# A change to a kernel

A Trainium2 kernel in raw Bass. Each change is traced through the code before it is run; then its result is given, and at the end why.

## The inputs

From the reference program:

~~~python
kernel_name = 'mk_perceiver_d2_seqx_r8_1d320a'
~~~

The reference program's inputs, by name, type and shape:

~~~text
x: float32 [64, 64, 128]
ctx_1024: float32 [64, 128, 128]
mask_BxS2_bf1: bool [64, 128]
L0_xattn_Wq: float32 [128, 128]
L0_xattn_bq: float32 [128]
L0_xattn_Wk: float32 [128, 128]
L0_xattn_bk: float32 [128]
L0_xattn_Wv: float32 [128, 128]
L0_xattn_bv: float32 [128]
L0_xattn_Wo: float32 [128, 128]
L0_xattn_bo: float32 [128]
L0_attn_Wqkv: float32 [128, 384]
L0_attn_bqkv: float32 [384]
L0_attn_Wg: float32 [128, 341]
L0_attn_bg: float32 [341]
L0_attn_Wu: float32 [128, 341]
L0_attn_bu: float32 [341]
L0_attn_Wd: float32 [341, 128]
L0_attn_bd: float32 [128]
L0_attn_g1: float32 [128]
L0_attn_b1: float32 [128]
L0_attn_g2: float32 [128]
L0_attn_b2: float32 [128]
L0_ffn_gate_w: float32 [16, 128]
L0_ffn_w_gate_up: float32 [16, 128, 128]
L0_ffn_w_down: float32 [16, 64, 128]
L0_ffn_shared_w_gate: float32 [352, 128]
L0_ffn_shared_w_up: float32 [352, 128]
L0_ffn_shared_w_down: float32 [128, 352]
L0_ffn_shared_gate_w: float32 [1, 128]
L1_xattn_Wq: float32 [128, 128]
L1_xattn_bq: float32 [128]
L1_xattn_Wk: float32 [128, 128]
L1_xattn_bk: float32 [128]
L1_xattn_Wv: float32 [128, 128]
L1_xattn_bv: float32 [128]
L1_xattn_Wo: float32 [128, 128]
L1_xattn_bo: float32 [128]
L1_ffn_Wg: float32 [128, 8]
L1_ffn_Ws1: float32 [128, 256]
L1_ffn_Ws3: float32 [128, 256]
L1_ffn_Ws2: float32 [256, 128]
L1_ffn_We1: float32 [8, 128, 256]
L1_ffn_We3: float32 [8, 128, 256]
L1_ffn_We2: float32 [8, 256, 128]
~~~

## The kernel

This version passes the check below. Parts that the changes do not touch are left out, as marked.

~~~python
from contextlib import ExitStack, contextmanager
import numpy as np
import concourse.bass as bass
from concourse import mybir
F32 = mybir.dt.float32
F32R = mybir.dt.float32r
BF16 = mybir.dt.bfloat16
U8 = mybir.dt.uint8
ALU = mybir.AluOpType
ACT = mybir.ActivationFunctionType
AX = mybir.AxisListType
P = 128
B, S, D = 64, 64, 128
SK = 128
H, DH = 16, 8
T = B * S // P
CH = 512
NC = B * S // CH
TPC = CH // P
G, J = 4, 4
# ... lines 21 to 24 left out
def head_constants():
    sel = np.zeros((P, G, 4, P), np.float32)
    for g in range(G):
        for which, blocks in enumerate(((0, 1), (2, 3), (0, 2), (1, 3))):
            for r in blocks:
# ... lines 30 to 35 left out
    for row in range(P):
        mask4[row, row % W32 // DH] = 1.0
    return sel.reshape(P, -1), selm.reshape(64, -1), mask4
def spread_constants(experts_of_block):
    m = np.zeros((P, len(experts_of_block), P), np.float32)
    for f, row in enumerate(experts_of_block):
        for col, e in enumerate(row):
# ... lines 43 to 49 stand in the diff
def after(eng, sem, count):
    if not isinstance(count, int) or count > 0:
        eng.wait_ge(sem, count)
def in_pairs(eng, n, step, peel=1):
    for p in range(peel):
        step(2 * p, 0)
        step(2 * p + 1, 1)
# ... lines 57 to 70 left out
def span(start, n):
    return slice(start, start + n) if isinstance(start, int) else bass.ds(start, n)
def cols(ap, at, n):
# ... lines 74 to 77 left out
def f32(ap):
    return ap.bitcast(F32)
class Mem:
    def __init__(self, nc, stack, name):
        self.nc, self.stack, self.name, self.sems = nc, stack, name, []
    def sb(self, name, shape, dt=F32):
        return self.stack.enter_context(self.nc.sbuf_tensor(f"{self.name}_{name}", shape, dt))
    def ps(self, name, shape, dt=F32):
        return self.stack.enter_context(self.nc.psum_tensor(f"{self.name}_{name}", shape, dt))
    def sem(self, name):
        s = self.nc.alloc_semaphore(f"{self.name}_{name}")
        self.sems.append(s)
        return s
# ... lines 91 to 97 left out
def layernorm(nc, name, src, eps, ident, xnT=None, nat=None, gain=None, shift=None, add_to=None):
    with phase(nc, name) as m:
# ... lines 100 to 107 left out
        stats_done, aggr_done = m.sem("stats_done"), m.sem("aggr_done")
        power_set, ve_ready, rstd_ready = m.sem("power_set"), m.sem("ve_ready"), m.sem("rstd_ready")
        shifts_ready, normed, scaled, xn_ready = (m.sem("shifts_ready"), m.sem("normed"), m.sem("scaled"),
                                                  m.sem("xn_ready"))
        turned, added = m.sem("turned"), m.sem("added")
# ... lines 113 to 116 left out
        with nc.Block() as block:
            @block.vector
            def _(dve):
                def shift_of(k):
                    dve.wait_ge(rstd_ready, k + 1)
                    dve.scalar_tensor_tensor(out=shifts[:, tiles(k)], in0=meanvar[:, tiles(k), 0], scalar=-1.0,
                                             in1=rstd[:, tiles(k)], op0=ALU.mult, op1=ALU.mult).then_inc(shifts_ready, 1)
                def scale(k):
                    dve.wait_ge(normed, k + 1)
                    dve.tensor_tensor(xn(k), xn(k), cols(gain[:, :], 1, TPC), ALU.mult).then_inc(scaled, 1)
# ... lines 127 to 132 left out
                def evacuate(k):
                    dve.wait_ge(turned, k + 1)
# ... lines 135 to 175 left out
            if xnT is not None:
                @block.tensor
                def _(pe):
                    for k in range(NC):
# ... lines 180 to 182 left out
                        op.then_inc(turned, 1)
def load(nc, name, pairs):
    with phase(nc, name) as m:
        loaded = m.sem("loaded")
        with nc.Block() as block:
            @block.sync
            def _(sp):
                for dst, src in pairs[0::2]:
                    sp.dma_start(dst, src).then_inc(loaded, 16)
                sp.wait_ge(loaded, 16 * len(pairs))
            @block.scalar
            def _(act):
                for dst, src in pairs[1::2]:
                    act.dma_start(dst, src).then_inc(loaded, 16)
def transpose_all(nc, name, jobs, ident):
    with phase(nc, name) as m:
        bank = m.ps("bank", [P, 2, TPC, P])
        turned, evacuated = m.sem("turned"), m.sem("evacuated")
        groups = [jobs[i:i + TPC] for i in range(0, len(jobs), TPC)]
        with nc.Block() as block:
            @block.tensor
            def _(pe):
                for n, group in enumerate(groups):
# ... lines 206 to 209 left out
                    op.then_inc(turned, 1)
            @block.vector
            def _(dve):
                for n, group in enumerate(groups):
                    dve.wait_ge(turned, n + 1)
                    for i, (dst, src) in enumerate(group):
                        p, q = src.shape
                        dve.tensor_copy(dst, bank[0:q, n % 2, i, 0:p]).then_inc(evacuated, 1)
def split(nc, name, jobs):
    with phase(nc, name) as m:
        hi_done = m.sem("hi_done")
        with nc.Block() as block:
            @block.vector
            def _(dve):
                for n, (hi, lo, a) in enumerate(jobs):
                    dve.tensor_copy(hi, a).then_inc(hi_done, 1)
                for n, (hi, lo, a) in enumerate(jobs):
                    if lo is not None:
                        dve.wait_ge(hi_done, n + 1)
                        dve.tensor_tensor(lo, a, f32(hi), ALU.subtract)
def keys_values(nc, name, ctx, Kh, Kl, V, WkT, WvT, bk, bv_all, ident, mask=None):
    n = B * SK // CH
    per = CH // SK
    with phase(nc, name) as m:
        ctx_nat = m.sb("ctx_nat", [P, 2, per, D])
        ctxT = m.sb("ctxT", [P, 2, CH])
        keep = m.sb("keep", [P, 2, CH], U8)
        y = m.sb("y", [P, 2, CH])
        bank_t, bank_k, bank_v = m.ps("bank_t", [P, 2, CH]), m.ps("bank_k", [P, 2, CH]), m.ps("bank_v", [P, 2, CH])
# ... lines 239 to 262 stand in the diff
                    op.then_inc(turned, 1)
                def chunk(c, par):
                    if not (isinstance(c, int) and c + 1 >= n):
                        turn(c + 1, 1 - par)
                    pe.wait_ge(ctxT_ready, c + 1)
                    after(pe, y_ready, c - 1)
                    pe.matmul(bank_k[:, par, :], WkT[:, :], ctxT[:, par, :], start=True, stop=True).then_inc(k_done, 1)
                    after(pe, v_stored, c - 1)
                    for i in range(per):
# ... lines 272 to 274 left out
                turn(0, 0)
                in_pairs(pe, n, chunk)
            @block.scalar
            def _(act):
                def chunk(c, par):
                    act.wait_ge(turned, c + 1)
                    after(act, v_done, c - 1)
                    act.activation(ctxT[:, par, :], bank_t[:, par, :], ACT.Copy).then_inc(ctxT_ready, 1)
                    if not (isinstance(c, int) and c == 0):
                        high(c - 1, 1 - par)
                def high(c, par):
                    act.wait_ge(y_ready, c + 1)
                    act.activation(Kh[:, span(c * CH, CH)], y[:, par, :], ACT.Copy).then_inc(hi_ready, 1)
                in_pairs(act, n, chunk)
                high(n - 1, 1)
            @block.vector
            def _(dve):
                def chunk(c, par):
                    dve.wait_ge(k_done, c + 1)
# ... lines 294 to 300 stand in the diff
                        dve.tensor_scalar(y[:, par, :], bank_k[:, par, :], bk[:, 0:1], None, ALU.add).then_inc(y_ready, 1)
                    dve.wait_ge(v_done, c + 1)
                    dve.tensor_tensor(V[:, span(c * per, per), :],
                                      bank_v[:, par, :].rearrange("p (i d) -> p i d", d=D),
                                      cols(bv_all[:, :], 1, per), ALU.add).then_inc(v_stored, 1)
                    if not (isinstance(c, int) and c == 0):
                        low(c - 1, 1 - par)
                def low(c, par):
                    dve.wait_ge(hi_ready, c + 1)
                    dve.tensor_tensor(Kl[:, span(c * CH, CH)], y[:, par, :], f32(Kh[:, span(c * CH, CH)]),
                                      ALU.subtract).then_inc(lo_ready, 1)
                in_pairs(dve, n, chunk)
                low(n - 1, 1)
def half(c, par):
    return (c - par) // 2 + 1
def queries(nc, name, xnT, Qh, Ql, WqT, bq):
    with phase(nc, name) as m:
        bank = m.ps("bank", [P, 2, CH])
        y = m.sb("y", [P, 2, CH])
        q_done, y_ready, hi_ready, lo_ready = m.sem("q_done"), m.sem("y_ready"), m.sem("hi_ready"), m.sem("lo_ready")
        with nc.Block() as block:
# ... lines 322 to 329 left out
            def _(act):
                def chunk(k, par):
                    act.wait_ge(q_done, k + 1)
                    after(act, lo_ready, k - 1)
                    act.activation(y[:, par, :], bank[:, par, :], ACT.Identity, bias=bq[:, 0:1]).then_inc(y_ready, 1)
                in_pairs(act, NC, chunk)
            @block.vector
            def _(dve):
                def chunk(k, par):
                    dve.wait_ge(y_ready, k + 1)
                    dve.tensor_copy(Qh[:, span(k * CH, CH)], y[:, par, :]).then_inc(hi_ready, 1)
                    dve.wait_ge(hi_ready, k + 1)
                    dve.tensor_tensor(Ql[:, span(k * CH, CH)], y[:, par, :], f32(Qh[:, span(k * CH, CH)]),
                                      ALU.subtract).then_inc(lo_ready, 1)
                in_pairs(dve, NC, chunk)
def attention(nc, name, Kh, Kl, V, Qh, Ql, AT, con, nk, scale, den_eps=None, mask=None, mask_bias=None):
# ... lines 346 to 350 left out
    ident, sel, selm, mask4 = con["ident"], con["sel"], con["selm"], con["mask4"]
    with phase(nc, name) as m:
# ... lines 353 to 365 left out
        ps_o = m.ps("ps_o", [P, 2, J, S])
        ps_t = m.ps("ps_t", [P, P])
        k_done, q_done, k_copied, q_copied = m.sem("k_done"), m.sem("q_done"), m.sem("k_copied"), m.sem("q_copied")
        mp_done, mx_done, mneg_ready = m.sem("mp_done"), m.sem("mx_done"), m.sem("mneg_ready")
        mt_done, mt_hi, mt_ready = m.sem("mt_done"), m.sem("mt_hi"), m.sem("mt_ready")
        st_done, addm_done, exp_done = m.sem("st_done"), m.sem("addm_done"), m.sem("exp_done")
        pv_done, own_ready, summed = m.sem("pv_done"), m.sem("own_ready"), m.sem("summed")
        eps_added, inverted, at_ready = m.sem("eps_added"), m.sem("inverted"), m.sem("at_ready")
        v_copied, set_up = m.sem("v_copied"), m.sem("set_up")
        if mask is not None:
# ... lines 376 to 378 left out
            mask_in, mrow_ready = [m.sem("mask_in0"), m.sem("mask_in1")], m.sem("mrow_ready")
# ... lines 380 to 387 left out
        with nc.Block() as block:
            @block.tensor
            def _(pe):
# ... lines 391 to 420 left out
                def unit(u, i, e):
                    pe.wait_ge(mneg_ready, u + 1)
                    pe.transpose(ps_t[:, :], mneg[:, i % 2, :], ident[:, :]).then_inc(mt_done, 1)
# ... lines 424 to 456 left out
                pe.wait_ge(set_up, 3 if own else 4 if mask is not None else 2)
# ... lines 458 to 465 left out
            def _(act):
# ... lines 467 to 471 left out
                def spread(u, i, e):
# ... lines 473 to 478 left out
                def load_mask(u, i):
                    after(act, mrow_ready, u - 1)
                    act.dma_start(mrow8[:, i % 2], mask[span(u, 1), :]).then_inc(mask_in[i % 2], 16)
                def unit(u, i, e):
# ... lines 483 to 490 left out
                    if mask_bias is not None:
                        act.activation(out, src, ACT.Exp, scale=scale, bias=mask_bias[:, span(u, 1)]).then_inc(exp_done, 1)
# ... lines 493 to 529 left out
            def _(dve):
                def mask_row(u, i):
                    dve.wait_ge(mask_in[i % 2], half(u, i % 2) * 16)
                    after(dve, mp_done, u - 1)
                    dve.tensor_scalar(mrow[0:1, i % 2], mrow8[:, i % 2], -MASKED_UNSCALED, MASKED_UNSCALED,
                                      ALU.mult, ALU.add).then_inc(mrow_ready, 1)
# ... lines 536 to 538 left out
                def negate(u, i):
                    dve.wait_ge(mx_done, u + 1)
                    after(dve, mt_done, u - 1)
                    dve.tensor_scalar(mneg[:, i % 2, 0:64].rearrange("p (a b) -> p a b", a=2)[:, :, 0:PAIRS],
                                      cols(mx[:, i % 2], 1, 2), -1.0, None, ALU.mult).then_inc(mneg_ready, 1)
                def minus_max_hi(u, i):
                    dve.wait_ge(mt_done, u + 1)
                    after(dve, addm_done, u - 1)
                    dve.tensor_copy(mt2[:, i % 2], ps_t[0:64, :]).then_inc(mt_hi, 1)
# ... lines 548 to 592 left out
                dve.wait_ge(set_up, 4 if mask is not None else 2)
# ... lines 594 to 605 left out
def project_add(nc, name, AT, x, ident, WT=None, bias=None):
    with phase(nc, name) as m:
        bank, bank_t = m.ps("bank", [P, 2, CH]), m.ps("bank_t", [P, 2, TPC, D])
        y = m.sb("y", [P, 2, CH])
        projected, y_ready, turned, added = m.sem("projected"), m.sem("y_ready"), m.sem("turned"), m.sem("added")
        with nc.Block() as block:
            @block.tensor
            def _(pe):
                def chunk(k, par):
# ... lines 615 to 618 left out
                    pe.wait_ge(y_ready, k + 1)
# ... lines 620 to 622 left out
                    op.then_inc(turned, 1)
                in_pairs(pe, NC, chunk)
            @block.scalar
            def _(act):
                def chunk(k, par):
                    after(act, turned, k - 1)
                    if WT is not None:
                        act.wait_ge(projected, k + 1)
                        act.activation(y[:, par, :], bank[:, par, :], ACT.Identity, bias=bias[:, 0:1]).then_inc(y_ready, 1)
                    else:
                        act.activation(y[:, par, :], AT[:, span(k * CH, CH)], ACT.Copy).then_inc(y_ready, 1)
                in_pairs(act, NC, chunk)
            @block.vector
            def _(dve):
                def chunk(k, par):
                    dve.wait_ge(turned, k + 1)
# ... lines 639 to 641 left out
def route(nc, name, xnT, gateT, E, combT, ident, sigmoid_gate, shared_gate):
    EX = E + 1 if shared_gate else E
    LOW, HIT = -3.0e38, 3.2e38
    with phase(nc, name) as m:
# ... lines 646 to 657 left out
        logits_done, lT_ready, turned, L_ready = m.sem("logits_done"), m.sem("lT_ready"), m.sem("turned"), m.sem("L_ready")
        step, act_step, best_done, marked_done = m.sem("step"), m.sem("act_step"), m.sem("best_done"), m.sem("marked_done")
        prepared, comb_ready, c_turned, c_hi, c_lo = (m.sem("prepared"), m.sem("comb_ready"), m.sem("c_turned"),
                                                      m.sem("c_hi"), m.sem("c_lo"))
        with nc.Block() as block:
# ... lines 663 to 668 left out
            def _(pe):
                def chunk(k, par):
# ... lines 671 to 677 left out
                    op.then_inc(turned, 1)
# ... lines 679 to 686 left out
            def _(act):
                def chunk(k, par):
                    act.wait_ge(logits_done, k + 1)
                    after(act, turned, k - 1)
                    act.activation(lT[:, par, :], bank[:, par, :], ACT.Copy).then_inc(lT_ready, 1)
                in_pairs(act, NC, chunk)
                if sigmoid_gate:
                    act.wait_ge(L_ready, NC)
# ... lines 695 to 701 left out
            def _(dve):
# ... lines 703 to 708 left out
                def chunk(k, par):
                    dve.wait_ge(turned, k + 1)
                    dve.tensor_copy(L[:, span(k * TPC, TPC), :], bank_t[:, par, :, 0:EX]).then_inc(L_ready, 1)
                in_pairs(dve, NC, chunk)
                dve.wait_ge(L_ready, NC)
# ... lines 714 to 742 left out
                chain(dve.scalar_tensor_tensor(out=marked[:, :, 0:E], in0=marked[:, :, 0:E], scalar=HIT,
                                               in1=numerators, op0=ALU.is_equal, op1=ALU.mult))
                chained()
                for at in (0, 32):
                    dve.tensor_tensor(C[:, :, at:at + E], marked[:, :, 0:E], den[:, :, 0:1].broadcast_to([P, T, E]),
                                      ALU.mult).then_inc(comb_ready, 1)
# ... lines 749 to 753 left out
                    dve.tensor_copy(C[:, :, 0:64].rearrange("p t (a e) -> p t a e", a=2)[:, :, :, E:EX],
                                    cols(e1[:, :, E:EX], 2, 2)).then_inc(comb_ready, 1)
                for k in range(NC):
                    dve.wait_ge(c_turned, k + 1)
                    out = combT[:, span(k * CH, CH)]
                    dve.tensor_copy(out, bank_c[:, k % 2, :]).then_inc(c_hi, 1)
                    dve.wait_ge(c_hi, k + 1)
# ... lines 761 to 785 stand in the diff
                        pe.wait_ge(x_ready, k + 1)
                    after(pe, sg_ready, n - 1)
                    for w, xs, start in ((gh, Xh, True), (gl, Xh, False), (gh, Xl, False)):
                        op = pe.matmul(ps_g[0:r, b, :], w, xs[:, par, :], start=start, stop=not start and xs is Xl)
                    op.then_inc(g_done, 1)
                    after(pe, hm_ready, n - 1)
# ... lines 792 to 832 stand in the diff
                        if bg is None:
                            op = act.activation(sg[0:r, b, :], ps_g[0:r, b, :], ACT.Silu)
# ... lines 835 to 851 stand in the diff
                def halves(k, par):
                    after(dve, u_done, (k - 1) * F)
                    src = xnT[:, span(k * CH, CH)]
# ... lines 855 to 891 stand in the diff
                    dve.scalar_tensor_tensor(out=xs, in0=ps_t[:, :, :], scalar=out_scale, in1=xs,
# ... lines 893 to 898 stand in the diff
        tT = m.sb("tT", [P, 2, P])
        qa, qb, qe, qp = (m.sb(s, [P, 2, P]) for s in ("qa", "qb", "qe", "qp"))
        kv = m.sb("kv", [P, 2, 2 * D + 1])
        ka, ke, kp = (m.sb(s, [P, 2, D]) for s in ("ka", "ke", "kp"))
        state = m.sb("state", [P, 2, 2, D + 1])
        den = m.sb("den", [P, 2, 1])
        ps_q, ps_kv = m.ps("ps_q", [P, 2, 512]), m.ps("ps_kv", [P, 2, 512])
        ps_s, ps_n = m.ps("ps_s", [P, 2, 512]), m.ps("ps_n", [P, 2, 512])
        set_up, tT_ready, qkv_done = m.sem("set_up"), m.sem("tT_ready"), m.sem("qkv_done")
        q_min, q_max, kv_read, k_min = m.sem("q_min"), m.sem("q_max"), m.sem("kv_read"), m.sem("k_min")
        exp_done, features, state_done = m.sem("exp_done"), m.sem("features"), m.sem("state_done")
        state_ready, num_done, den_step, x1_ready = (m.sem("state_ready"), m.sem("num_done"), m.sem("den_step"),
                                                     m.sem("x1_ready"))
        with nc.Block() as block:
            @block.gpsimd
            def _(pool):
                pool.memset(kv[:, :, 2 * D:], 1.0).then_inc(set_up, 1)
                def tile(t, par):
                    after(pool, qkv_done, t - 1)
                    pool.wait_ge(set_up, 1)
                    pool.tensor_copy(tT[:, par, :], xnT[:, span(t * P, P)]).then_inc(tT_ready, 1)
                in_pairs(pool, T, tile)
            @block.tensor
            def _(pe):
# ... lines 923 to 928 left out
                def tile(t, par):
# ... lines 930 to 933 left out
                    for s in range(2):
                        rows = slice(S * s, S * s + S)
# ... lines 936 to 947 left out
            def _(act):
                def tile(t, par):
# ... lines 950 to 956 left out
                    act.activation(state[:, par, :, :], ps_s[:, :, 0:D + 1], ACT.Copy).then_inc(state_ready, 1)
                in_pairs(act, T, tile)
            @block.vector
            def _(dve):
# ... lines 961 to 978 left out
                def divide(t, par):
# ... lines 980 to 984 left out
                    dve.scalar_tensor_tensor(out=x1[:, t, :], in0=ps_n[:, par, 0:D], scalar=den[:, par, 0:1],
                                             in1=xn[:, t, :], op0=ALU.mult, op1=ALU.add).then_inc(x1_ready, 1)
# ... lines 987 to 994 left out
def centre(nc, name, xnT, hi, lo):
    with phase(nc, name) as m:
        mean = m.sb("mean", [P, B])
        y = m.sb("y", [P, 2, CH])
        per = CH // S
        step, summed, y_ready, hi_ready, lo_ready = (m.sem("step"), m.sem("summed"), m.sem("y_ready"),
                                                     m.sem("hi_ready"), m.sem("lo_ready"))
        with nc.Block() as block:
            @block.vector
            def _(dve):
# ... lines 1005 to 1008 left out
                dve.wait_ge(summed, NC)
                dve.tensor_scalar(mean[:, :], mean[:, :], 1.0 / S, None, ALU.mult).then_inc(step, 1)
                dve.wait_ge(step, 1)
                for k in range(NC):
                    after(dve, lo_ready, k - 1)
                    yk = y[:, k % 2, :]
                    dve.tensor_tensor(yk.rearrange("p (b s) -> p b s", s=S),
                                      xnT[:, span(k * CH, CH)].rearrange("p (b s) -> p b s", s=S),
                                      cols(mean[:, span(k * per, per)], 2, S), ALU.subtract).then_inc(y_ready, 1)
                    dve.wait_ge(y_ready, k + 1)
                    dve.tensor_copy(hi[:, span(k * CH, CH)], yk).then_inc(hi_ready, 1)
# ... lines 1020 to 1022 left out
def store(nc, name, out, x):
    with phase(nc, name) as m:
        stored = m.sem("stored")
        with nc.Block() as block:
            @block.sync
            def _(sp):
                for k in range(NC):
                    sp.dma_start(out[:, span(k * TPC, TPC), :], x[:, span(k * TPC, TPC), :]).then_inc(stored, 16)
                sp.wait_ge(stored, 16 * NC)
def cross_attention(nc, tag, a, x, con, attn_eps, den_eps, mask=None):
    with ExitStack() as stack:
        def sb(name, shape, dt=F32):
            return stack.enter_context(nc.sbuf_tensor(f"{tag}_{name}", shape, dt))
        WT = {w: sb(f"{w}T", [P, D]) for w in ("Wq", "Wk", "Wv", "Wo")}
        bq, bk, bo, bv_all = sb("bq", [P, 1]), sb("bk", [P, 1]), sb("bo", [P, 1]), sb("bv_all", [P, D])
        mask_bias = sb("mask_bias", [P, B]) if mask is not None else None
        with ExitStack() as early:
            raw = early.enter_context(nc.sbuf_tensor(f"{tag}_raw", [P, 4, D], F32))
            jobs = [(raw[:, i, :], a[f"{tag}_{w}"]) for i, w in enumerate(WT)]
# ... lines 1042 to 1044 left out
            if mask is not None:
                keep8 = early.enter_context(nc.sbuf_tensor(f"{tag}_keep8", [B, SK], U8))
                keep = early.enter_context(nc.sbuf_tensor(f"{tag}_keep", [B, SK], F32))
                jobs += [(keep8[:, :], mask)]
                turns += [(mask_bias[:, :], keep[:, :])]
            load(nc, f"{tag}_load", jobs)
            if mask is not None:
                elementwise(nc, f"{tag}_keep_bias", lambda dve: dve.tensor_scalar(
                    keep[:, :], keep8[:, :], -MASKED, MASKED, ALU.mult, ALU.add))
            transpose_all(nc, f"{tag}_turn", turns, con["ident"])
        xnT = sb("xnT", [P, B * S])
        layernorm(nc, f"{tag}_ln", x, 1e-5, con["ident"], xnT=xnT)
        Kh, Kl = sb("Kh", [P, B * SK], F32R), sb("Kl", [P, B * SK], F32R)
        V = sb("V", [P, B, D])
        keys_values(nc, f"{tag}_kv", a["ctx_1024"], Kh, Kl, V, WT["Wk"], WT["Wv"], bk, bv_all, con["ident"], mask)
        Qh, Ql = sb("Qh", [P, B * S], F32R), sb("Ql", [P, B * S], F32R)
        queries(nc, f"{tag}_q", xnT, Qh, Ql, WT["Wq"], bq)
        attention(nc, f"{tag}_att", Kh, Kl, V, Qh, Ql, xnT, con, SK, float(DH) ** -0.5, den_eps, mask, mask_bias)
        project_add(nc, f"{tag}_out", xnT, x, con["ident"], WT["Wo"], bo)
# ... lines 1064 to 1066 left out
        def _(dve):
            op(dve)
def linear_block(nc, a, x, con):
    pre = "L0_attn_"
    with ExitStack() as stack:
        def sb(name, shape, dt=F32):
            return stack.enter_context(nc.sbuf_tensor(f"la_{name}", shape, dt))
# ... lines 1074 to 1079 stand in the diff
        vecs = {n: sb(n, [P, D]) for n in ("g1", "b1", "g2", "b2")}
        jobs = [(Wqkv[:, :], a[pre + "Wqkv"]), (Wg[:, :], a[pre + "Wg"]), (Wu[:, :], a[pre + "Wu"]),
                (bq[:, :], a[pre + "bqkv"][0:D].unsqueeze(1)),
                (bkv_all[:, :], a[pre + "bqkv"][D:3 * D].unsqueeze(0).broadcast_to([P, 2 * D])),
                (bd[:, :], a[pre + "bd"].unsqueeze(1))]
        for i, r in enumerate(rows):
            at = slice(P * i, P * i + r)
            jobs += [(Wd[0:r, i, :], a[pre + "Wd"][at, :]), (bg[0:r, i:i + 1], a[pre + "bg"][at].unsqueeze(1)),
# ... lines 1088 to 1094 stand in the diff
        layernorm(nc, "la_ln1", x1, 1e-5, con["ident"], xnT=xnT, nat=xn, gain=vecs["g1"], shift=vecs["b1"])
# ... lines 1096 to 1102 stand in the diff
def moe0(nc, a, x, con):
    pre = "L0_ffn_"
    NB = L0_E * L0_F // P
    rows = [P, P, L0_SHARED - 2 * P]
    with ExitStack() as stack:
# ... lines 1108 to 1128 stand in the diff
            for i, r in enumerate(rows):
                at = slice(P * i, P * i + r)
                jobs += [(raw[0:r, i, 0, :], a[pre + "shared_w_gate"][at, :]),
                         (raw[0:r, i, 1, :], a[pre + "shared_w_up"][at, :])]
            elementwise(nc, "m0_zero", lambda dve: dve.memset(gates[:, :], 0.0))
            load(nc, "m0_load", jobs)
            turns = [(gateT[:, :], gates[:, :])]
            for i, r in enumerate(rows):
                at = slice(P * i, P * i + r)
                turns += [(shT[:, 0, at], raw[0:r, i, 0, :]), (shT[:, 1, at], raw[0:r, i, 1, :]),
                          (wd[0:r, NB + i, :], rawd[:, at])]
            transpose_all(nc, "m0_turn", turns, con["ident"])
            pick = wgu[:, :, :].rearrange("p (b e) (s f) -> p s b e f", e=2, s=2)
            jobs = []
            for b in range(NB):
                for s, (hi, lo) in enumerate(((gh, gl), (uh, ul))):
                    jobs.append((hi[:, b, :].rearrange("p (e f) -> p e f", e=2),
                                 lo[:, b, :].rearrange("p (e f) -> p e f", e=2), pick[:, s, b]))
            for s, (hi, lo) in enumerate(((gh, gl), (uh, ul))):
# ... lines 1148 to 1160 stand in the diff
    FB = L1_F // P
    NB = L1_E * FB
    with ExitStack() as stack:
# ... lines 1164 to 1176 stand in the diff
                v = raw[:, :, :].rearrange("p (e b) r -> p e (b r)", b=FB)
                jobs += [(v[:, 0:L1_E, :], a[pre + we].rearrange("e d f -> d e f")), (v[:, L1_E, :], a[pre + ws])]
            jobs += [(wd[:, 0:NB, :], a[pre + "We2"].rearrange("e f d -> (e f) d").rearrange("(b r) d -> r b d", r=P)),
                     (wd[:, NB:, :], a[pre + "Ws2"].rearrange("(b r) d -> r b d", r=P))]
# ... lines 1181 to 1193 stand in the diff
        def sb(name, shape, dt=F32):
            return stack.enter_context(nc.sbuf_tensor(f"sa_{name}", shape, dt))
        xn, xnT, AT = sb("xn", [P, T, D]), sb("xnT", [P, B * S]), sb("AT", [P, B * S])
        hi, lo = sb("hi", [P, B * S], F32R), sb("lo", [P, B * S], F32R)
        layernorm(nc, "sa_ln", x, 1e-5, con["ident"], xnT=xnT, nat=xn)
        centre(nc, "sa_centre", xnT, hi, lo)
        attention(nc, "sa_att", hi, lo, xn, hi, lo, AT, con, S, 1.0)
        project_add(nc, "sa_out", AT, x, con["ident"])
STAGES = 6
def perceiver_kernel(nc, a, out, stages=STAGES):
    x_dram = a["x"].rearrange("b s d -> (b s) d").rearrange("(t p) d -> p t d", p=P)
    out_dram = out.rearrange("b s d -> (b s) d").rearrange("(t p) d -> p t d", p=P)
    with ExitStack() as stack:
        def sb(name, shape, dt=F32):
            return stack.enter_context(nc.sbuf_tensor(name, shape, dt))
        x = sb("x", [P, T, D])
        ident = sb("ident", [P, P])
        mask4 = sb("mask4", [P, J])
        sel, selm = sb("sel", [P, G, 4, P], F32R), sb("selm", [64, PAIRS, P], BF16)
        with nc.sbuf_tensor("sel_raw", [P, G * 4 * P], F32) as sel_raw, \
                nc.sbuf_tensor("selm_raw", [64, PAIRS * P], F32) as selm_raw:
            load(nc, "first", [(x[:, :, :], x_dram), (ident[:, :], a["c_ident"]), (mask4[:, :], a["c_mask4"]),
                               (sel_raw[:, :], a["c_sel"]), (selm_raw[:, :], a["c_selm"])])
            split(nc, "sels", [(sel[:, :, :, :].rearrange("p a b c -> p (a b c)"), None, sel_raw[:, :]),
# ... lines 1218 to 1258 left out
~~~

## The check

Each version is built for the chip and then run in the instruction-level simulator with its race detector on. The run must end, and the outputs must be finite and agree with the reference within bounds. A version can fail by a data race, a semaphore race, a deadlock, NaN or inf, wrong values, a read of memory that it has not written, or a refusal by the build. The simulator fills memory that was never written with NaN and refuses most reads of bytes that still belong to an earlier tile.

## Change 1, to the kernel above

~~~diff
--- before.py
+++ after.py
@@ -43,7 +43,7 @@
             m[e, f, col] = m[32 + e, f, col] = 1.0
     return m.reshape(P, -1)
 L0_E, L0_F, L0_SHARED = 16, 64, 352
-L0_SPREAD = [[2 * f] * 64 + [2 * f + 1] * 64 for f in range(8)] + [[16] * P] * 3
+L0_SPREAD = [[2 * f] * 64 + [2 * f + 1] * 64 for f in range(8)] + [[16] * P]
 L1_E, L1_F = 8, 256
 L1_SPREAD = [[e] * P for e in range(8)]
 L0_H = 341
@@ -239,24 +239,23 @@
         ctx_in = [m.sem("ctx_in0"), m.sem("ctx_in1")]
         turned, ctxT_ready, k_done, v_done = m.sem("turned"), m.sem("ctxT_ready"), m.sem("k_done"), m.sem("v_done")
         y_ready, hi_ready, lo_ready, v_stored = m.sem("y_ready"), m.sem("hi_ready"), m.sem("lo_ready"), m.sem("v_stored")
-        loads = 2 if mask is not None else 1
+        keep_in = [m.sem("keep_in0"), m.sem("keep_in1")]
         with nc.Block() as block:
             @block.sync
             def _(sp):
                 def chunk(c, par):
                     after(sp, turned, c - 1)
-                    if mask is not None:
-                        after(sp, y_ready, c - 1)
                     sp.dma_start(ctx_nat[:, par], ctx[span(c * per, per), :, :].rearrange("b k d -> k b d"))\
                       .then_inc(ctx_in[par], 16)
                     if mask is not None:
+                        after(sp, y_ready, c - 1)
                         rows = mask[span(c * per, per), :].rearrange("b k -> (b k)").unsqueeze(0)
-                        sp.dma_start(keep[:, par], rows.broadcast_to([P, CH])).then_inc(ctx_in[par], 16)
+                        sp.dma_start(keep[:, par], rows.broadcast_to([P, CH])).then_inc(keep_in[par], 16)
                 in_pairs(sp, n, chunk)
             @block.tensor
             def _(pe):
                 def turn(c, par):
-                    pe.wait_ge(ctx_in[par], half(c, par) * 16 * loads)
+                    pe.wait_ge(ctx_in[par], half(c, par) * 16)
                     after(pe, ctxT_ready, c - 1)
                     for i in range(per):
                         op = pe.transpose(bank_t[:, par, P * i:P * i + P], ctx_nat[:, par, i, :], ident[:, :])
@@ -294,7 +293,7 @@
                     after(dve, hi_ready, c - 1)
                     after(dve, lo_ready, c - 1)
                     if mask is not None:
-                        dve.wait_ge(ctx_in[par], half(c, par) * 16 * loads)
+                        dve.wait_ge(keep_in[par], half(c, par) * 16)
                         dve.scalar_tensor_tensor(out=y[:, par, :], in0=bank_k[:, par, :], scalar=bk[:, 0:1],
                                                  in1=keep[:, par, :], op0=ALU.add, op1=ALU.mult).then_inc(y_ready, 1)
                     else:
@@ -761,25 +760,32 @@
                     dve.tensor_tensor(out[32:64], bank_c[32:64, k % 2, :], f32(out)[32:64], ALU.subtract).then_inc(c_lo, 1)
 def gated_ffn(nc, name, xnT, blocks, x, ident, combT=None, out_bias=None, out_scale=1.0):
     F = len(blocks)
-    weighted = [f for f in range(F) if blocks[f][6] is not None]
-    NW = len(weighted)
+    weighted = [f for f in range(F) if blocks[f][7] is not None]
+    makers = [f for f in weighted if f == 0 or blocks[f][7] is not blocks[f - 1][7]]
+    NM = len(makers)
     with phase(nc, name) as m:
         Xh, Xl = m.sb("Xh", [P, 2, CH], F32R), m.sb("Xl", [P, 2, CH], F32R)
-        sg, hm, h = m.sb("sg", [P, 2, CH]), m.sb("hm", [P, 2, CH]), m.sb("h", [P, 2, CH])
-        y = m.sb("y", [P, 2, CH])
+        sg, hm, h = m.sb("sg", [P, 2, CH]), m.sb("hm", [P, CH]), m.sb("h", [P, 2, CH])
+        Hh, Hl = m.sb("Hh", [P, 2, CH], F32R), m.sb("Hl", [P, 2, CH], F32R)
+        y = m.sb("y", [P, CH])
         ps_g, ps_u, ps_w = m.ps("ps_g", [P, 2, CH]), m.ps("ps_u", [P, 2, CH]), m.ps("ps_w", [P, CH])
         ps_o, ps_t = m.ps("ps_o", [P, 2, CH]), m.ps("ps_t", [P, TPC, D])
         xh_ready, x_ready = m.sem("xh_ready"), m.sem("x_ready")
         g_done, u_done, w_done, down_done = m.sem("g_done"), m.sem("u_done"), m.sem("w_done"), m.sem("down_done")
         sg_ready, hm_ready, h_ready = m.sem("sg_ready"), m.sem("hm_ready"), m.sem("h_ready")
+        h_hi, h_lo = m.sem("h_hi"), m.sem("h_lo")
         y_ready, turned, added = m.sem("y_ready"), m.sem("turned"), m.sem("added")
         def slot(f, par):
             return (par * F + f) % 2
+        def before(k, par, f, lag):
+            if f >= lag:
+                return k, par, f - lag
+            return None if isinstance(k, int) and k == 0 else (k - 1, 1 - par, f - lag + F)
         with nc.Block() as block:
             @block.tensor
             def _(pe):
                 def gates(k, par, f):
-                    gh, gl, uh, ul, _, r, spread, _, _ = blocks[f]
+                    gh, gl, uh, ul, _, _, r, _, _, _ = blocks[f]
                     b = slot(f, par)
                     n = k * F + f
                     if f == 0:
@@ -792,41 +798,48 @@
                     for w, xs, start in ((uh, Xh, True), (ul, Xh, False), (uh, Xl, False)):
                         op = pe.matmul(ps_u[0:r, b, :], w, xs[:, par, :], start=start, stop=not start and xs is Xl)
                     op.then_inc(u_done, 1)
-                    if spread is not None:
-                        if f == weighted[0]:
-                            after(pe, h_ready, (k - 1) * F + weighted[-1] + 1)
-                        else:
-                            after(pe, h_ready, n)
-                        pe.matmul(ps_w[0:r, :], spread[:, 0:r], combT[:, span(k * CH, CH)], start=True, stop=True)\
-                          .then_inc(w_done, 1)
+                def weights(k, f):
+                    if f == makers[0]:
+                        after(pe, h_ready, (k - 1) * F + weighted[-1] + 1)
+                    else:
+                        after(pe, h_ready, k * F + f)
+                    pe.matmul(ps_w[:, :], blocks[f][7], combT[:, span(k * CH, CH)], start=True, stop=True)\
+                      .then_inc(w_done, 1)
                 def down(k, par, f):
-                    _, _, _, _, wd, r, _, _, _ = blocks[f]
+                    _, _, _, _, dh, dl, r, _, _, _ = blocks[f]
+                    b = slot(f, par)
                     if f == 0:
                         after(pe, y_ready, k - 1)
-                    pe.wait_ge(h_ready, k * F + f + 1)
-                    pe.matmul(ps_o[:, par, :], wd, h[0:r, slot(f, par), :], start=f == 0, stop=f == F - 1)\
+                    pe.wait_ge(h_lo, k * F + f + 1)
+                    pe.matmul(ps_o[:, par, :], dh, Hh[0:r, b, :], start=f == 0, stop=False)
+                    pe.matmul(ps_o[:, par, :], dl, Hh[0:r, b, :], start=False, stop=False)
+                    pe.matmul(ps_o[:, par, :], dh, Hl[0:r, b, :], start=False, stop=f == F - 1)\
                       .then_inc(down_done, 1)
-                def turn(k, par):
+                def turn(k):
                     pe.wait_ge(y_ready, k + 1)
                     after(pe, added, k)
                     for i in range(TPC):
-                        op = pe.transpose(ps_t[:, i, :], y[:, par, P * i:P * i + P], ident[:, :])
+                        op = pe.transpose(ps_t[:, i, :], y[:, P * i:P * i + P], ident[:, :])
                     op.then_inc(turned, 1)
                 def chunk(k, par):
                     for f in range(F):
                         gates(k, par, f)
-                        if f > 0:
-                            down(k, par, f - 1)
-                        if f == 1 and not (isinstance(k, int) and k == 0):
-                            turn(k - 1, 1 - par)
-                    down(k, par, F - 1)
+                        old = before(k, par, f, 2)
+                        if old is not None:
+                            down(*old)
+                        if f in makers:
+                            weights(k, f)
+                        if f == 2 and not (isinstance(k, int) and k == 0):
+                            turn(k - 1)
                 in_pairs(pe, NC, chunk)
-                turn(NC - 1, 1)
+                down(NC - 1, 1, F - 2)
+                down(NC - 1, 1, F - 1)
+                turn(NC - 1)
             @block.scalar
             def _(act):
                 def chunk(k, par):
                     for f in range(F):
-                        r, bg = blocks[f][5], blocks[f][7]
+                        r, bg = blocks[f][6], blocks[f][8]
                         b = slot(f, par)
                         act.wait_ge(g_done, k * F + f + 1)
                         after(act, hm_ready, k * F + f - 1)
@@ -835,17 +848,26 @@
                         else:
                             op = act.activation(sg[0:r, b, :], ps_g[0:r, b, :], ACT.Silu, bias=bg)
                         op.then_inc(sg_ready, 1)
-                        if f == 0 and not (isinstance(k, int) and k == 0):
+                        old = before(k, par, f, 1)
+                        if old is not None:
+                            high(*old)
+                        if f == 1 and not (isinstance(k, int) and k == 0):
                             finish(k - 1, 1 - par)
+                def high(k, par, f):
+                    r, b, n = blocks[f][6], slot(f, par), k * F + f
+                    act.wait_ge(h_ready, n + 1)
+                    after(act, down_done, n - 1)
+                    act.activation(Hh[0:r, b, :], h[0:r, b, :], ACT.Copy).then_inc(h_hi, 1)
                 def finish(k, par):
                     act.wait_ge(down_done, (k + 1) * F)
-                    after(act, turned, k - 1)
+                    after(act, turned, k)
                     if out_bias is None:
-                        op = act.activation(y[:, par, :], ps_o[:, par, :], ACT.Copy)
+                        op = act.activation(y[:, :], ps_o[:, par, :], ACT.Copy)
                     else:
-                        op = act.activation(y[:, par, :], ps_o[:, par, :], ACT.Identity, bias=out_bias[:, 0:1])
+                        op = act.activation(y[:, :], ps_o[:, par, :], ACT.Identity, bias=out_bias[:, 0:1])
                     op.then_inc(y_ready, 1)
                 in_pairs(act, NC, chunk)
+                high(NC - 1, 1, F - 1)
                 finish(NC - 1, 1)
             @block.vector
             def _(dve):
@@ -855,37 +877,38 @@
                     dve.tensor_copy(Xh[:, par, :], src).then_inc(xh_ready, 1)
                     dve.wait_ge(xh_ready, k + 1)
                     dve.tensor_tensor(Xl[:, par, :], src, f32(Xh[:, par, :]), ALU.subtract).then_inc(x_ready, 1)
-                def weight(k, par, f):
-                    r, b, n = blocks[f][5], slot(f, par), k * F + f
-                    dve.wait_ge(hm_ready, n + 1)
-                    if blocks[f][6] is not None:
-                        dve.wait_ge(w_done, k * NW + weighted.index(f) + 1)
-                        after(dve, down_done, n - 1)
-                        dve.tensor_tensor(h[0:r, b, :], hm[0:r, b, :], ps_w[0:r, :], ALU.mult).then_inc(h_ready, 1)
+                def low(k, par, f):
+                    r, b, n = blocks[f][6], slot(f, par), k * F + f
+                    dve.wait_ge(h_hi, n + 1)
+                    after(dve, down_done, n - 1)
+                    dve.tensor_tensor(Hl[0:r, b, :], h[0:r, b, :], f32(Hh[0:r, b, :]), ALU.subtract).then_inc(h_lo, 1)
                 def chunk(k, par):
                     for f in range(F):
-                        r, bu, b, n = blocks[f][5], blocks[f][8], slot(f, par), k * F + f
+                        r, bu, b, n = blocks[f][6], blocks[f][9], slot(f, par), k * F + f
+                        old = before(k, par, f, 1)
+                        plain = blocks[f][7] is None
                         dve.wait_ge(sg_ready, n + 1)
                         dve.wait_ge(u_done, n + 1)
-                        plain = blocks[f][6] is None
-                        if plain:
-                            after(dve, down_done, n - 1)
-                        dst = (h if plain else hm)[0:r, b, :]
+                        dst = h[0:r, b, :] if plain else hm[0:r, :]
                         if bu is None:
                             op = dve.tensor_tensor(dst, sg[0:r, b, :], ps_u[0:r, b, :], ALU.mult)
                         else:
                             op = dve.scalar_tensor_tensor(out=dst, in0=ps_u[0:r, b, :], scalar=bu,
                                                           in1=sg[0:r, b, :], op0=ALU.add, op1=ALU.mult)
                         op.then_inc(hm_ready, 1)
+                        if old is not None:
+                            low(*old)
+                        dve.wait_ge(hm_ready, n + 1)
                         if plain:
-                            dve.wait_ge(hm_ready, n + 1)
                             dve.sem_inc(h_ready, 1)
                         else:
-                            weight(k, par, f)
+                            made = sum(mk <= f for mk in makers)
+                            dve.wait_ge(w_done, k * NM + made)
+                            dve.tensor_tensor(h[0:r, b, :], hm[0:r, :], ps_w[0:r, :], ALU.mult).then_inc(h_ready, 1)
+                        if f == 0 and not (isinstance(k, int) and k + 1 >= NC):
+                            halves(k + 1, 1 - par)
                         if f == 2 and not (isinstance(k, int) and k == 0):
                             add(k - 1)
-                    if not (isinstance(k, int) and k + 1 >= NC):
-                        halves(k + 1, 1 - par)
                 def add(k):
                     dve.wait_ge(turned, k + 1)
                     xs = x[:, span(k * TPC, TPC), :]
@@ -893,6 +916,7 @@
                                              op0=ALU.mult, op1=ALU.add).then_inc(added, 1)
                 halves(0, 0)
                 in_pairs(dve, NC, chunk)
+                low(NC - 1, 1, F - 1)
                 add(NC - 1)
 def linear_attention(nc, name, xn, xnT, x1, Wq, Wkv, bq, bkv_all):
     with phase(nc, name) as m:
@@ -1074,6 +1098,7 @@
         rows = [P, P, L0_H - 2 * P]
         Wqkv = sb("Wqkv", [P, 3 * D])
         Wg, Wu, Wd = sb("Wg", [P, L0_H]), sb("Wu", [P, L0_H]), sb("Wd", [P, 3, D])
+        dh, dl = sb("dh", [P, 3, D], F32R), sb("dl", [P, 3, D], F32R)
         gh, gl, uh, ul = (sb(n, [P, L0_H], F32R) for n in ("gh", "gl", "uh", "ul"))
         bq, bkv_all = sb("bq", [P, 1]), sb("bkv_all", [P, 2 * D])
         bg, bu, bd = sb("bg", [P, 3]), sb("bu", [P, 3]), sb("bd", [P, 1])
@@ -1088,7 +1113,8 @@
                      (bu[0:r, i:i + 1], a[pre + "bu"][at].unsqueeze(1))]
         jobs += [(v[:, :], a[pre + n].unsqueeze(0).broadcast_to([P, D])) for n, v in vecs.items()]
         load(nc, "la_load", jobs)
-        split(nc, "la_split", [(gh[:, :], gl[:, :], Wg[:, :]), (uh[:, :], ul[:, :], Wu[:, :])])
+        split(nc, "la_split", [(gh[:, :], gl[:, :], Wg[:, :]), (uh[:, :], ul[:, :], Wu[:, :])] +
+              [(dh[0:r, i, :], dl[0:r, i, :], Wd[0:r, i, :]) for i, r in enumerate(rows)])
         xn, xnT, x1 = sb("xn", [P, T, D]), sb("xnT", [P, B * S]), sb("x1", [P, T, D])
         layernorm(nc, "la_ln", x, 1e-5, con["ident"], xnT=xnT, nat=xn)
         linear_attention(nc, "la_att", xn, xnT, x1, Wqkv[:, 0:D], Wqkv[:, D:3 * D], bq, bkv_all)
@@ -1096,7 +1122,7 @@
         blocks = []
         for i, r in enumerate(rows):
             at = slice(P * i, P * i + r)
-            blocks.append((gh[:, at], gl[:, at], uh[:, at], ul[:, at], Wd[0:r, i, :], r, None,
+            blocks.append((gh[:, at], gl[:, at], uh[:, at], ul[:, at], dh[0:r, i, :], dl[0:r, i, :], r, None,
                            bg[0:r, i:i + 1], bu[0:r, i:i + 1]))
         gated_ffn(nc, "la_ffn", xnT, blocks, xn, con["ident"], out_bias=bd)
         layernorm(nc, "la_ln2", xn, 1e-5, con["ident"], gain=vecs["g2"], shift=vecs["b2"], add_to=x)
@@ -1108,21 +1134,21 @@
         def sb(name, shape, dt=F32):
             return stack.enter_context(nc.sbuf_tensor(f"m0_{name}", shape, dt))
         gh, gl, uh, ul = (sb(n, [P, NB + 3, P], F32R) for n in ("gh", "gl", "uh", "ul"))
-        wd = sb("wd", [P, NB + 3, D])
+        dh, dl = sb("dh", [P, NB + 3, D], F32R), sb("dl", [P, NB + 3, D], F32R)
         gateT = sb("gateT", [P, P])
         spread = sb("spread", [P, len(L0_SPREAD), P], F32R)
         with ExitStack() as early:
             def eb(name, shape, dt=F32):
                 return early.enter_context(nc.sbuf_tensor(f"m0_{name}", shape, dt))
             wgu = eb("wgu", [P, L0_E, 2 * L0_F])
+            wd = eb("wd", [P, NB + 3, D])
             raw = eb("raw", [P, 3, 2, D])
             rawd = eb("rawd", [P, L0_SHARED])
             shT = eb("shT", [P, 2, 3 * P])
             gates = eb("gates", [P, D])
             spread_raw = eb("spread_raw", [P, len(L0_SPREAD) * P])
             jobs = [(wgu[:, :, :], a[pre + "w_gate_up"].rearrange("e d f -> d e f")),
-                    (wd[:, 0:NB, :], a[pre + "w_down"].rearrange("(b e) f d -> (e f) b d", e=2)
-                     if False else a[pre + "w_down"].rearrange("e f d -> (e f) d").rearrange("(b r) d -> r b d", r=P)),
+                    (wd[:, 0:NB, :], a[pre + "w_down"].rearrange("e f d -> (e f) d").rearrange("(b r) d -> r b d", r=P)),
                     (rawd[:, :], a[pre + "shared_w_down"]),
                     (gates[0:L0_E, :], a[pre + "gate_w"]), (gates[L0_E:L0_E + 1, :], a[pre + "shared_gate_w"]),
                     (spread_raw[:, :], a["c_spread0"])]
@@ -1148,13 +1174,16 @@
                 flat = [v[:, NB:, :].rearrange("p b r -> p (b r)")[:, 0:L0_SHARED] for v in (hi, lo)]
                 jobs.append((flat[0], flat[1], shT[:, s, 0:L0_SHARED]))
             jobs.append((spread[:, :, :].rearrange("p b r -> p (b r)"), None, spread_raw[:, :]))
+            jobs += [(dh[:, 0:NB, :], dl[:, 0:NB, :], wd[:, 0:NB, :])]
+            jobs += [(dh[0:r, NB + i, :], dl[0:r, NB + i, :], wd[0:r, NB + i, :]) for i, r in enumerate(rows)]
             split(nc, "m0_split", jobs)
         xnT = sb("xnT", [P, B * S])
         combT = sb("combT", [P, B * S], F32R)
         layernorm(nc, "m0_ln", x, 1e-5, con["ident"], xnT=xnT)
         route(nc, "m0_route", xnT, gateT, L0_E, combT, con["ident"], False, True)
-        blocks = [(gh[:, f, 0:r], gl[:, f, 0:r], uh[:, f, 0:r], ul[:, f, 0:r], wd[0:r, f, :], r, spread[:, f, :],
-                   None, None) for f, r in enumerate([P] * NB + rows)]
+        spreads = [spread[:, f, :] for f in range(NB + 1)]
+        blocks = [(gh[:, f, 0:r], gl[:, f, 0:r], uh[:, f, 0:r], ul[:, f, 0:r], dh[0:r, f, :], dl[0:r, f, :], r,
+                   spreads[min(f, NB)], None, None) for f, r in enumerate([P] * NB + rows)]
         gated_ffn(nc, "m0_ffn", xnT, blocks, x, con["ident"], combT=combT)
 def moe1(nc, a, x, con):
     pre = "L1_ffn_"
@@ -1164,13 +1193,14 @@
         def sb(name, shape, dt=F32):
             return stack.enter_context(nc.sbuf_tensor(f"m1_{name}", shape, dt))
         gh, gl, uh, ul = (sb(n, [P, NB + FB, P], F32R) for n in ("gh", "gl", "uh", "ul"))
-        wd = sb("wd", [P, NB + FB, D])
+        dh, dl = sb("dh", [P, NB + FB, D], F32R), sb("dl", [P, NB + FB, D], F32R)
         gateT = sb("gateT", [P, P])
         spread = sb("spread", [P, L1_E, P], F32R)
         with ExitStack() as early:
             def eb(name, shape, dt=F32):
                 return early.enter_context(nc.sbuf_tensor(f"m1_{name}", shape, dt))
             raw_g, raw_u = eb("raw_g", [P, NB + FB, P]), eb("raw_u", [P, NB + FB, P])
+            wd = eb("wd", [P, NB + FB, D])
             spread_raw = eb("spread_raw", [P, L1_E * P])
             jobs = [(gateT[:, 0:L1_E], a[pre + "Wg"]), (spread_raw[:, :], a["c_spread1"])]
             for raw, we, ws in ((raw_g, "We1", "Ws1"), (raw_u, "We3", "Ws3")):
@@ -1181,13 +1211,15 @@
             elementwise(nc, "m1_zero", lambda dve: dve.memset(gateT[:, :], 0.0))
             load(nc, "m1_load", jobs)
             split(nc, "m1_split", [(gh[:, :, :], gl[:, :, :], raw_g[:, :, :]), (uh[:, :, :], ul[:, :, :], raw_u[:, :, :]),
+                                   (dh[:, :, :], dl[:, :, :], wd[:, :, :]),
                                    (spread[:, :, :].rearrange("p b r -> p (b r)"), None, spread_raw[:, :])])
         xnT = sb("xnT", [P, B * S])
         combT = sb("combT", [P, B * S], F32R)
         layernorm(nc, "m1_ln", x, 1e-5, con["ident"], xnT=xnT)
         route(nc, "m1_route", xnT, gateT, L1_E, combT, con["ident"], True, False)
-        blocks = [(gh[:, f, :], gl[:, f, :], uh[:, f, :], ul[:, f, :], wd[:, f, :], P,
-                   spread[:, f // FB, :] if f < NB else None, None, None) for f in range(NB + FB)]
+        spreads = [spread[:, e, :] for e in range(L1_E)] + [None]
+        blocks = [(gh[:, f, :], gl[:, f, :], uh[:, f, :], ul[:, f, :], dh[:, f, :], dl[:, f, :], P,
+                   spreads[f // FB], None, None) for f in range(NB + FB)]
         gated_ffn(nc, "m1_ffn", xnT, blocks, x, con["ident"], combT=combT, out_scale=1.0 / 3.0)
 def self_attention(nc, x, con):
     with ExitStack() as stack:
~~~

### Trace

1. Hunks in order.
- `L0_SPREAD` shrinks to 9 rows.
- `keys_values`: the mask DMA gets `keep_in[par]`; the `y_ready` wait moves after the ctx DMA; the waits become `half*16`.
- `gated_ffn`: `hm` and `y` become single buffers. `Hh`/`Hl` F32R and semaphores `h_hi`/`h_lo` are added. Down becomes three F32R matmuls, lagging by 2. `weights` runs only for `makers`. `high` is on ACT, `low` on DVE, and `halves` moves to f==0.
- `linear_block`, `moe0`, `moe1`: `dh`/`dl` are split from `Wd`/`wd`; block tuples have 10 fields; spread APs are shared.

2. Spread. Rows 0..7 serve expert pairs and row 8 is `[16]*P`. `spreads` has NB+1=9 entries and `min(f, NB)` gives 8 for f=8,9,10. One Python object is reused, so `is not` yields makers 0..8, NM=9. In moe1, `f // FB` gives makers 0,2,..,14, NM=8, with f=16,17 plain. The third shared block has r=352-256=96, and `ps_w[:, :]` covers it. The construction of `c_spread0` is left out.

3. keys_values. Can a wait be met by the wrong DMA? For c=2, `turned>=1` precedes the ctx DMA, and PE met `ctx_in[0]>=16` before that turn. For keep, `y_ready>=1` means DVE read keep slot 0 after `keep_in[0]>=16`. Each semaphore has one DMA outstanding per slot. Chunk c needs only y(c-2), so SP cannot close a cycle. DVE now omits the ctx wait, but it reads only `keep`, and `bank_k` is covered by `k_done`.

4. Space and banks. PSUM: 2+2+1+2+1=8 banks, unchanged. `gated_ffn` SBUF: `Hh`,`Hl` add 8 KiB, and `hm`,`y` give back 4. moe1 keeps `gh..ul` at 36 KiB, `dh,dl` 18, `xnT`+`combT` 32 and ffn 28, beside `x` 16 and the selectors: far below 208 KiB.

5. New operands. `Wd[0:r, i, :]` is split only over r=128,128,85, the loaded rows. In m0, `wd[:,0:NB]` comes from the load and `wd[0:r,NB+i]` from the transposes; `split` runs while `early` is open. In m1 both `wd` ranges are loaded. `down` reads `Hh[0:r]`, `dh[0:r]`: equal K, N=512, one bank. An ACT Copy into F32R is the form `Kh` uses, and DVE subtract into F32R is the form `Kl` uses.

6. Indices. Slot parity is that of n=kF+f. With F=11, k=1, f=0: (11+0)%2=1, n=11. `before(1,1,0,2)` gives (0,0,9): slot 1, n=9, correct. `before(0,0,0,·)` gives None, and NC=8 makes the final par 1. Smallest F is 3, so f==2 exists.

7. PE trip, F=11, k=0. gates0, weights0, gates1, weights1, gates2, down0, weights2. down0 needs `h_lo>=1`. DVE issues low(0) in f=1 after hm(1), needing gates1 and silu1. low(0) needs `h_hi>=1`, which is high(0) on ACT after silu1, itself needing `h_ready>=1`, from h(0) with `w_done>=1`. All precede down0. weights2 needs `h_ready>=2`: h(1) uses weights1, already issued. No cycle.

8. Chunk border, F=3, k=1. PE: gates n=3, down(1), gates 4, down(2), gates 5, down(3), turn(0). ACT: silu3, high(2), silu4, high(3), finish(0). finish needs `down_done>=3`, that is down(2), whose low(2) DVE issues in f=0. silu5 follows finish, while gates5 needs only silu3 and hm(3). `add(0)` at f=2 needs turn(0), after down(3), whose low(3) ran at f=1. It proceeds. At the tail, low(23), high(23), down 22, down 23 and turn match up.

9. Cross-engine reuse.
- `Hh`: high(n) waits `down_done>=n-1`, so down(n-2) is complete; `Hl` likewise.
- `h`: high(n-2)'s read is closed by `h_hi>=n-1` in low(n-2), before n writes.
- `ps_w`: in moe1 f=2 waits `h_ready>=kF+2`. The first maker waits `(k-1)*18+16`, the last weighted h. Non-makers reuse the same values, `made` counting f=9,10 as 9.
- `ps_o[par]`: `y_ready>=k-1` covers finish(k-2). The single `y`: finish(k-1) waits `turned>=k-1`.
- `Xh`: `halves(k+1)` waits `u_done>=k*F`, all of chunk k-1's reads.
- `combT` is only read.

10. `h_ready` mixes instruction increments and `dve.sem_inc`. Can the sequencer's one overtake h(15)'s in moe1? Before `sem_inc` for f=16, low(15) waits `h_hi`, which ACT raises after `h_ready` counts h(15). The increments are ordered. `hm_ready>=n+1` also guarantees that the plain result landed before being announced.

11. Single `hm`: h(n-1) reads it and hm(n) writes it, both on DVE. Does a semaphore chain prove that the read ended? `u_done>=n+1` comes from gates(n), preceded by weights(n-1), which needs only h(n-2). `sg_ready` comes after high(n-2). So it rests on the engine alone. The pair is a write after a read. The Trainium skill's PSUM and TensorE pages describe a strict FIFO queue and its VectorE page a flush between ops, and the same-engine hazard that the VectorE page measures is a read after a write. Here each element's read is issued before the later instruction's write. `centre` does place `after(dve, lo_ready, k - 1)` for such a pair, so whether the detector asks for it stays open.

12. The same form occurs in `h`: low(n-2) reads slot b and, in la, hm(n) writes it with no `h_lo` wait on DVE. high's cross-engine read is closed, so again only in-queue write after read remains. Reads after writes have waits: `hm_ready` before h, and `h_hi` (implying `h_ready`) before low. `Xh` to `Xl` waits `xh_ready`.

13. Values. hi/lo products dh·Hh, dl·Hh, dh·Hl drop only lo·lo, the same scheme as the gates. `start=f == 0` is on the first matmul alone and `stop` on the last, with one group per bank at a time.

14. Weighing. Counts, slots, banks and space close. No cycle, unwritten read or wrong operand appeared. The riskiest new access is the single `hm` overwritten after h(n-1), which rests on DVE queue order; its fresh result is guarded by `dve.wait_ge(hm_ready, n + 1)`. If the detector demands a semaphore there, a data race would be met first in la's `h`. The forecast is a pass, with that doubt kept.

Verdict before the run: it passes the check (chance of passing: 66 in 100).

### Result

The version failed with a data race.

~~~text
RaceCondition: Single-core race (core 0)
WRITE(la_ffn_h) without proper synchronization with prior op READ(la_ffn_h) which is DVE instruction #1215, but this WRITE is only synchronized with DVE instructions through #1214.
Prior Instruction I-3919 : DVE TensorTensor wait:S[la_ffn_h_hi]>=1 out=[dt.float32r@la_ffn_Hl_set:[[1024, 128], [1, 512]]] in=[dt.float32@la_ffn_h_set:[[1024, 128], [1, 512]], dt.float32@la_ffn_Hh_set:[[1024, 128], [1, 512]]] op=AluOpType.subtract  update:S[la_ffn_h_lo]++1
Current Instruction I-3924 : DVE TensorScalarPtr wait:S[la_ffn_u_done]>=3 out=[dt.float32@la_ffn_h_set:[[1024, 85], [1, 512]]] in=[dt.float32@la_ffn_ps_u_set:[[1024, 85], [1, 512]], dt.float32@la_bu_set+2:[[3, 85], [1, 1]], dt.float32@la_ffn_sg_set:[[1024, 85], [1, 512]]] op0=AluOpType.add reverse0=False op1=AluOpType.mult reverse1=False apply_transpose=False is_tensor_scalar_addr=False is_scalar_tensor_tensor=True is_tensor_tensor_scan=False negate_second_output=False  update:S[la_ffn_hm_ready]++1
~~~

## Trying a fix

Step 12 names this pair and step 14 the place: low(0), DVE #1215, reads `la_ffn_h`; hm(2), at `u_done>=3`, overwrites that slot, ordered only through #1214. The write must wait for `h_lo`. Step 11's single `hm` needs `h_ready` likewise. Waiting on both keeps the buffers.

~~~diff
--- before.py
+++ after.py
@@ -888,4 +888,7 @@
                         old = before(k, par, f, 1)
                         plain = blocks[f][7] is None
+                        after(dve, h_lo, n - 1)
+                        if not plain:
+                            after(dve, h_ready, n)
                         dve.wait_ge(sg_ready, n + 1)
                         dve.wait_ge(u_done, n + 1)
~~~

`h_lo>=n-1` counts low(n-2), the last DVE read of the slot, and covers the weighted write of `h` too. `h_ready>=n` counts h(n-1), the last read of `hm`. Both producers stand earlier in the DVE stream, so neither wait can close a cycle, and no space is added. What remains is a fault in moe0, moe1 or masked `keys_values` that this stop may have hidden, or one in the left-out spread constants. Chance of passing: 86 in 100.

The patched version passed the check.

The run confirms that the two waits together pass; neither was tested alone, and the patched version was not run on a chip. The patch cures the fault and keeps the single `hm`, giving up queueing hm(n) before h(n-1) completes. "counts h(n-1), the last read of `hm`" is false at f=0 in moe1 after the first chunk: n-1 is plain there, and the last read is f=15's, which the count still implies. The printed code shows no further place to mend.

## Why change 1 failed

The message points to the rule: in this checker a DVE write needs a wait or an explicit drain that proves a prior read of its bytes ended, even one on the same engine.

Before the change `h` had no DVE reader; `after(dve, down_done, n - 1)` covered PE's. Two-slot `hm` was covered through `u_done`, since gates(n) followed down(n-2), which waited for h(n-2).

Chip harm is unclear: the VectorE page measures a read after a write, not this.

The trace in hindsight. Step 12 named the exact pair, then let it pass as "only in-queue write after read". Step 11 assumed that queue order suffices; its claim that each read is issued before the later write goes further than the pages, which give a strict FIFO queue and a flush between ops, and it omitted the VectorE page's warning that a next op not held starts earlier. The deleted `after(dve, down_done, n - 1)` was never listed, and the `after(dve, lo_ready, k - 1)` seen in `centre` pointed to the checker's rule.

Step 11's `hm` case is a second unordered pair, likely a race too, but no run had the first wait without the second. Step 11 missed that two places are covered already: f=1 of all chunks but the last, by the `xh_ready` wait in `halves` after h(n-1), and f=0 in moe1, by the `h_hi` wait of low(15). Elsewhere the patched version's `after(dve, h_ready, n)` supplies the order. Step 14 therefore chose a pass over two open pairs.

To carry over. When a change adds a reader of a rotating buffer on the engine that writes it, or cuts its slots to one, check that the next write to that slot stands behind an explicit drain of that engine, or behind a wait, its own or an earlier one on that engine, on a semaphore implying the read's completion. In this checker, queue order on DVE does not replace that wait.
